# A change to a kernel

A Trainium2 kernel in raw Bass. Each change is traced through the code before it is run; then its result is given, and at the end why.

## The inputs

From the reference program:

~~~python
kernel_name = 'mk_flamingo_gated_d2_seqx_r8_4c889a'
~~~

The reference program's inputs, by name, type and shape:

~~~text
x: float32 [16, 128, 128]
ctx_1024: float32 [16, 128, 128]
mask_1x1xSxS2_bf1: bool [1, 1, 128, 128]
g_xattn: float32 [2]
g_ffn: float32 [2]
L0_xattn_wq: float32 [128, 128]
L0_xattn_wk: float32 [128, 128]
L0_xattn_wv: float32 [128, 128]
L0_xattn_wo: float32 [128, 128]
L0_xattn_wb1: float32 [64, 1]
L0_xattn_wb2: float32 [128, 64]
L0_xattn_wg1: float32 [64, 8]
L0_xattn_wg2: float32 [8, 64]
L0_ffn_router_w: float32 [8, 128]
L0_ffn_gate_w: float32 [8, 128, 256]
L0_ffn_gate_b: float32 [8, 256]
L0_ffn_up_w: float32 [8, 128, 256]
L0_ffn_up_b: float32 [8, 256]
L0_ffn_down_w: float32 [8, 256, 128]
L0_ffn_down_b: float32 [8, 128]
L1_xattn_Wq: float32 [128, 128]
L1_xattn_bq: float32 [128]
L1_xattn_Wk: float32 [128, 128]
L1_xattn_bk: float32 [128]
L1_xattn_Wv: float32 [128, 128]
L1_xattn_bv: float32 [128]
L1_xattn_Wp: float32 [128, 128]
L1_xattn_bp: float32 [128]
L1_ffn_Wg: float32 [128, 8]
L1_ffn_W1: float32 [8, 128, 256]
L1_ffn_W2: float32 [8, 256, 128]
~~~

## The kernel

This version passes the check below. Parts that the changes do not touch are left out, as marked.

~~~python
import concourse.bass as bass
from concourse import mybir
from contextlib import ExitStack
P = 128
NB = 16
D = 128
H = 16
DH = D // H
HQ = 4
HID = 64
NCH = 4
TPC = NB // NCH
CH = TPC * P
NE = 8
FF = 256
NF = FF // P
CAP = NB * P // NE
EPS = 1e-5
MASKED = -1e30
THRESHOLD_STEPS = 15
C_IDENT, C_BLOCK, C_SUM16, C_TRI16 = 0, 128, 256, 384
C_HEAD, C_QUAD, C_GROUP, C_KEY, C_END = 512, 528, 532, 536, 544
W_Q0, W_K0, W_V0, W_O0, W_Q1, W_K1, W_V1, W_P1 = range(8)
class Count:
    def __init__(self, engine, semaphore):
        self.engine, self.semaphore, self.base, self.k = engine, semaphore, 0, 0
    def done(self, instruction):
        self.k += 1
        return instruction.then_inc(self.semaphore, 1)
    def wait(self):
        self.engine.wait_ge(self.semaphore, self.base + self.k)
    def enter(self, index, per):
        self.start, self.base, self.k = self.base + self.k, self.base + self.k + index * per, 0
        self.per = per
    def leave(self, iterations):
        assert self.k == self.per, (self.k, self.per)
        self.base, self.k = self.start + iterations * self.per, 0
def build(nc, i, out):
    fp32, bf16, i32, fp32r = mybir.dt.float32, mybir.dt.bfloat16, mybir.dt.int32, mybir.dt.float32r
    ALU, ACT, AX = mybir.AluOpType, mybir.ActivationFunctionType, mybir.AxisListType
    ctx = ExitStack()
    with ctx:
        def sb(name, shape, dt=fp32):
            return ctx.enter_context(nc.sbuf_tensor(name, shape, dt))
        def sem(name):
            return ctx.enter_context(nc.semaphore(name))
# ... lines 47 to 65 left out
        SPLIT = 2
# ... lines 67 to 94 left out
        SPLITS = [(gate_w, gate_hi, gate_lo), (up_w, up_hi, up_lo), (w1, w1_hi, w1_lo)]
# ... lines 96 to 125 left out
        elog = sb("elog", [P, NB, NE])
        em = sb("em", [P, NB])
        one_row = sb("one_row", [1, P])
        xn_d = big[:, 0:NB * P].rearrange("p (t n) -> p t n", t=NB)
        xnT_d = big[:, NB * P:2 * NB * P].rearrange("p (c n) -> p c n", c=NCH)
        ql = big[:, 2 * NB * P:3 * NB * P].rearrange("p (c h d) -> p c h d", c=NCH, h=TPC * H)
        lo = big[:, 3 * NB * P:].rearrange("p (c h d) -> p c h d", c=NCH, h=TPC * H)
        qnT = hid[:, 0:NCH, :]
        loT = hid[:, NCH:2 * NCH, :]
        probs = sb("probs", [P, NE, NB])
        pS, ind, ind2, scan = (ctxT[:, 3 * CH + n * P:3 * CH + (n + 1) * P] for n in range(4))
        thr = sb("thr", [P, 1], i32)
        cand = sb("cand", [P, 3], i32)
# ... lines 139 to 150 left out
        ps = ctx.enter_context(nc.psum_tensor("ps", [P, 8, 512], fp32))
        def bank(n, parts=TPC):
            return ps[:, n, :].rearrange("p (t n) -> p t n", t=parts)
# ... lines 154 to 161 left out
        def square(n):
            return w[:, n * D:(n + 1) * D]
# ... lines 164 to 166 left out
        base_hidden, base_out, set_up, tanh_g = sem("base_hidden"), sem("base_out"), sem("set_up"), sem("tanh_g")
        w_hi, w_lo, ln_lo = sem("w_hi"), sem("w_lo"), sem("ln_lo")
        ln_var, ln_rstd, ln_xn, ln_T, ln_Ts, ln_all = (
            sem(n) for n in ("ln_var", "ln_rstd", "ln_xn", "ln_T", "ln_Ts", "ln_all"))
        a_q, a_k, a_v, a_qs, a_ks, a_vs = (sem(n) for n in ("a_q", "a_k", "a_v", "a_qs", "a_ks", "a_vs"))
        a_hid, a_gelu, a_gate, a_tanh, a_qg = (sem(n) for n in ("a_hid", "a_gelu", "a_gate", "a_tanh", "a_qg"))
# ... lines 173 to 179 left out
        d_q, d_qsh, d_qe, d_qinv, d_qn, d_qT, d_qTs, d_num, d_o, d_oT, d_oTs, d_y, d_x = (
            sem(n) for n in ("d_q", "d_qsh", "d_qe", "d_qinv", "d_qn", "d_qT", "d_qTs", "d_num", "d_o", "d_oT", "d_oTs",
                             "d_y", "d_x"))
        e_logit, e_shift, e_exp, e_p, e_pT, e_cnt, e_tot, e_ties, e_tie_tot, e_sel, e_selT, e_gated = (
            sem(n) for n in ("e_logit", "e_shift", "e_exp", "e_p", "e_pT", "e_cnt", "e_tot", "e_ties",
                             "e_tie_tot", "e_sel", "e_selT", "e_gated"))
        c_shift, c_exp, c_biased = sem("c_shift"), sem("c_exp"), sem("c_biased")
# ... lines 187 to 189 left out
        PARTS = [big[:, k * CH:(k + 1) * CH] for k in range(2 * NE)] + [
            m[:, 2 * k:2 * k + 2].rearrange(r, n=P) for m, r in (
                (w1, "p e (u n) -> p (e u) n"), (down_w, "p e f n -> p (e f) n")) for k in range(NE // 2)]
        def part(n):
            p = PARTS[n % len(PARTS)]
            return p.rearrange("p (t n) -> p t n", t=TPC) if len(p.shape) == 2 else p
        N_X, N_W, N_FFN = 16, 9 * 16, 7 * 16
        LN_D, LN_E, PAIRS = 2 * NCH, 3 * NCH, NCH // 2
        @block.sync
        def _(sp):
            sp.dma_start(cst[:, :], i["cst"]).then_inc(ld_w, 16)
            sp.dma_start(x[:, :, :], i["x"].rearrange("b p d -> p b d")).then_inc(ld_x, 16)
            sp.dma_start(w[:, :], i["w"]).then_inc(ld_w, 16)
            sp.dma_start(wg1[:, :, :], i["wg1"]).then_inc(ld_w, 16)
            sp.dma_start(wg2[:, :, :], i["wg2"]).then_inc(ld_w, 16)
            sp.dma_start(wb[:, :], i["wb"]).then_inc(ld_w, 16)
            sp.dma_start(rows[:, :], i["rows"].broadcast_to([P, 4 * D + 4])).then_inc(ld_w, 16)
            sp.dma_start(mask_u8[:, :, :], i["mask"]).then_inc(ld_w, 16)
            sp.dma_start(routers[:, :, :], i["routers"]).then_inc(ld_w, 16)
            sp.dma_start(down_b[:, :], i["down_b"]).then_inc(ld_w, 16)
            sp.dma_start(ctxT[:, :], i["ctxT"]).then_inc(ld_ctx, 16)
            sp.dma_start(gate_w[:, :, :], i["gate_w"].rearrange("e d f -> d e f")).then_inc(ld_ffn, 16)
            sp.dma_start(up_w[:, :, :], i["up_w"].rearrange("e d f -> d e f")).then_inc(ld_ffn, 16)
            sp.dma_start(down_w[:, :, :, :], i["down_w"].rearrange("e (f p) d -> p e f d", p=P)).then_inc(ld_ffn, 16)
            sp.dma_start(ffn_b[:, 0], i["gate_b"].rearrange("p (e f) -> p e f", e=NE)).then_inc(ld_ffn, 16)
            sp.dma_start(ffn_b[:, 1], i["up_b"].rearrange("p (e f) -> p e f", e=NE)).then_inc(ld_ffn, 16)
            sp.dma_start(w1[:, :, :], i["w1"].rearrange("e d f -> d e f")).then_inc(ld_ffn, 16)
            sp.dma_start(w2[:, :, :, :], i["w2"].rearrange("e (f p) d -> p e f d", p=P)).then_inc(ld_ffn, 16)
            sp.dma_start(ctxT_c[:, :], i["ctxT"][:, 0:CH]).then_inc(ld_ctx_c, 16)
            with sp.Fori(1, NCH) as c:
                sp.wait_ge(d_v, c)
                sp.dma_start(ctxT_c[:, :], i["ctxT"][:, bass.ds(c * CH, CH)]).then_inc(ld_ctx_c, 16)
            with sp.Fori(0, NCH) as c:
                sp.wait_ge(e_x, c + 1)
                sp.dma_start(out.rearrange("b p d -> p b d")[:, bass.ds(c * TPC, TPC), :],
                             x[:, bass.ds(c * TPC, TPC), :]).then_inc(stored, 16)
            sp.wait_ge(stored, 16 * NCH)
        @block.gpsimd
        def _(pool):
            step = Count(pool, pool_step)
            step.done(nc.gpsimd.memset(minus_half[:, :], -0.5))
            nc.gpsimd.memset(v_st[:, :, :, :], 0.0).then_inc(pool_step, 1)
            step.k += 1
            step.wait()
            step.done(nc.gpsimd.memset(v_st[:, :, :, DH:DH + 1], 1.0))
            step.wait()
            def layer_norm(k, slot, n=TPC):
                pool.wait_ge(ln_var, k + 1)
                nc.gpsimd.tensor_tensor(rstd[:, slot:slot + n], var_eps[:, slot:slot + n], minus_half[:, 0:n],
                                        ALU.pow).then_inc(ln_rstd, 1)
            def low_weights(first, m):
                full, high, low = SPLITS[m]
                for e in range(0, NE, SPLIT):
                    pool.wait_ge(w_hi, first + e // SPLIT + 1)
                    nc.gpsimd.tensor_tensor(low[:, e:e + SPLIT], full[:, e:e + SPLIT], high[:, e:e + SPLIT],
                                            ALU.subtract).then_inc(w_lo, 1)
            for c in range(NCH):
                layer_norm(c, c % 2 * TPC)
                if c >= NCH - 2:
                    low_weights((c - (NCH - 2)) * NE // SPLIT, c - (NCH - 2))
            pool.wait_ge(ld_w, N_W)
            def prepare(b, s):
                def expand(result, source, select):
                    nc.gpsimd.tensor_tensor(
                        result[:, s], source[:, bass.ds(b * P, P)].unsqueeze(1).broadcast_to([P, HQ, P]),
                        select.unsqueeze(2).broadcast_to([P, HQ, P]), ALU.mult).then_inc(b_prep, 1)
                expand(q_st, qg_all, group_sel)
                expand(k_bd, k_all, quad_sel)
                expand(k_st, k_all, group_sel)
                expand(q_bd, qg_all, quad_sel)
                if not isinstance(b, int):
                    pool.wait_ge(b_av, b - 1)
                nc.gpsimd.tensor_copy(v_st[:, s, :, 0:DH], v_all[:, b]).then_inc(b_prep, 1)
            pool.wait_ge(a_qg, 1)
            pool.wait_ge(a_ks, 1)
            pool.wait_ge(a_vs, 1)
            pool.wait_ge(w_lo, 2 * NE // SPLIT)
            prepare(0, 0)
            prepare(1, 1)
            pool.wait_ge(a_qg, NCH)
            pool.wait_ge(a_ks, NCH)
            pool.wait_ge(a_vs, NCH)
            with pool.Fori(1, NB // 2) as g:
                for s in range(2):
                    b = 2 * g + s
                    pool.wait_ge(b_st, 2 * b - 2)
                    prepare(b, s)
            tt = nc.gpsimd.tensor_tensor
            def then(instruction):
                step.done(instruction)
                step.wait()
            def all_keys(a):
                return a.unsqueeze(2).broadcast_to([P, TPC * H, DH])
            def keys_1(c):
                pool.wait_ge(d_kmax, c + 1)
                tt(kl[:, :, :], kl[:, :, :], all_keys(km[:, :]), ALU.subtract).then_inc(d_ksh, 1)
            def keys_2(c):
                pool.wait_ge(d_ke, c + 1)
                then(tt(half_k[:, :, 0:4], kl[:, :, 0:4], kl[:, :, 4:8], ALU.add))
                then(tt(half_k[:, :, 0:2], half_k[:, :, 0:2], half_k[:, :, 2:4], ALU.add))
                tt(km[:, :].unsqueeze(2), half_k[:, :, 0:1], half_k[:, :, 1:2], ALU.add).then_inc(d_ksum, 1)
                pool.wait_ge(d_kinv, c + 1)
                tt(kl[:, :, :], kl[:, :, :], all_keys(km[:, :]), ALU.mult).then_inc(d_kn, 1)
# ... lines 293 to 305 left out
            for c in range(NCH):
                pool.wait_ge(d_qinv, c + 1)
                tt(ql[:, c], ql[:, c], all_keys(qm[:, c]), ALU.mult).then_inc(d_qn, 1)
            low_weights(2 * NE // SPLIT, 2)
            for pair in range(PAIRS):
                layer_norm(LN_E + pair, 2 * pair * TPC, 2 * TPC)
            for c in range(NCH):
                tok = slice(c * CH, (c + 1) * CH)
                pool.wait_ge(ln_Ts, 3 * NCH + c + 1)
                pool.wait_ge(ln_all, NCH + c + 1)
                tt(xn_lo[:, tok], xnT_d[:, c, :], xn_hi[:, tok], ALU.subtract).then_inc(ln_lo, 1)
        @block.vector
        def _(dve):
# ... lines 319 to 349 left out
            def normalised(k, slot, tile, result, n=TPC):
                dve.wait_ge(ln_rstd, k + 1)
                for t in range(n):
                    nc.vector.tensor_scalar(result[:, t, :], x[:, tile + t, :], mv[:, slot + t, 0:1],
                                            rstd[:, slot + t:slot + t + 1], ALU.subtract, ALU.mult).then_inc(ln_xn, 1)
            def layer_norm(k, q, tile):
                variances(q * TPC, tile)
                if k >= 2:
                    dve.wait_ge(ln_T, k - 1)
                normalised(k, q * TPC, tile, xn[:, q])
            LN_STEPS = TPC + 6
            layer_norm(0, 0, 0)
            layer_norm(1, 1, TPC)
            for c in range(NCH):
                dve.wait_ge(a_k, c + 1)
                nc.vector.tensor_scalar(k_all[:, c * CH:(c + 1) * CH], ps[:, 2, :], kscale[:, 0:1], None,
                                        ALU.mult).then_inc(a_ks, 1)
                if c + 2 < NCH:
# ... lines 368 to 371 left out
            def maximum(b, s, g):
                dve.wait_ge(b_sn, 4 * b + g + 1)
                nc.vector.tensor_reduce(nmax[:, s, HQ * g:HQ * (g + 1)], bank(g % 2), AX.X, ALU.max,
                                        negate=True).then_inc(b_max, 1)
            def normalise(b):
                dve.wait_ge(b_nat, b + 1)
                av = ps[:, 7, :].rearrange("p (h d) -> p h d", h=H)
                step.done(nc.vector.tensor_scalar(rsum[:, :], av[:, :, DH], visible[:, 1:2], None, ALU.add))
                step.wait()
                step.done(nc.vector.reciprocal(rinv[:, :], rsum[:, :]))
                step.wait()
                nc.vector.tensor_tensor(ao[:, :].rearrange("p (a j d) -> p a j d", a=HQ, j=HQ), ps[:, 7, :].rearrange(
                    "p (a j d) -> p a j d", a=HQ, j=HQ)[:, :, :, 0:DH], rinv[:, :].rearrange(
                    "p (a j) -> p a j", a=HQ).unsqueeze(3).broadcast_to([P, HQ, HQ, DH]), ALU.mult).then_inc(b_ao, 1)
            def residual(b):
                dve.wait_ge(b_y, b + 1)
                nc.vector.scalar_tensor_tensor(x[:, b, :], ps[:, 7, P:2 * P], tg[:, 0:1], x[:, b, :],
                                               ALU.mult, ALU.add).then_inc(b_x, 1)
            def slot(b, s, last=False):
                if not isinstance(b, int) or b >= 2:
                    residual(b - 2)
                normalise(b - 1)
                if not last:
                    maximum(b + 1, 1 - s, 0)
                    maximum(b + 1, 1 - s, 1)
                    maximum(b + 1, 1 - s, 2)
                    maximum(b + 1, 1 - s, 3)
# ... lines 399 to 415 left out
            def wide(a):
                return a.unsqueeze(2).broadcast_to([P, TPC, NE])
            keys = key.unsqueeze(1).broadcast_to([P, TPC, NE])
            def then(instruction):
                step.done(instruction)
                step.wait()
            def router_1(c, logit_bank):
                dve.wait_ge(c_logit, c + 1)
                lg = ps[:, logit_bank, 0:TPC * NE].rearrange("p (t e) -> p t e", t=TPC)
                then(nc.vector.tensor_reduce(rm[:, :], lg, AX.X, ALU.max))
                nc.vector.tensor_tensor(logit[:, :, :], lg, wide(rm[:, :]), ALU.subtract).then_inc(c_shift, 1)
            def router_2(c):
                dve.wait_ge(c_exp, c + 1)
                then(nc.vector.tensor_reduce(rm[:, :], r1[:, :, :], AX.X, ALU.add))
                then(nc.vector.reciprocal(rm2[:, :], rm[:, :]))
                then(nc.vector.tensor_tensor(logit[:, :, :], r1[:, :, :], wide(rm2[:, :]), ALU.mult))
                then(nc.vector.tensor_reduce(rm[:, :], logit[:, :, :], AX.X, ALU.max))
                then(nc.vector.tensor_tensor(r1[:, :, :], logit[:, :, :], wide(rm[:, :]), ALU.is_equal))
                then(nc.vector.tensor_tensor(r2[:, :, :], r1[:, :, :], keys, ALU.mult))
                then(nc.vector.tensor_reduce(rm[:, :], r2[:, :, :], AX.X, ALU.max))
                then(nc.vector.tensor_tensor(sel1[:, :, :], r2[:, :, :], wide(rm[:, :]), ALU.is_equal))
            def router_3():
                then(nc.vector.scalar_tensor_tensor(r1[:, :, :], sel1[:, :, :], -2.0, logit[:, :, :], ALU.mult, ALU.add))
                then(nc.vector.tensor_reduce(rm[:, :], r1[:, :, :], AX.X, ALU.max))
                then(nc.vector.tensor_tensor(r2[:, :, :], r1[:, :, :], wide(rm[:, :]), ALU.is_equal))
                then(nc.vector.tensor_tensor(r1[:, :, :], r2[:, :, :], keys, ALU.mult))
                then(nc.vector.tensor_reduce(rm[:, :], r1[:, :, :], AX.X, ALU.max))
                then(nc.vector.tensor_tensor(r2[:, :, :], r1[:, :, :], wide(rm[:, :]), ALU.is_equal))
                then(nc.vector.tensor_tensor(r1[:, :, :], sel1[:, :, :], r2[:, :, :], ALU.add))
            def router_4(c):
                then(nc.vector.tensor_tensor(r2[:, :, :], r1[:, :, :], logit[:, :, :], ALU.mult))
                then(nc.vector.tensor_reduce(rm[:, :], r2[:, :, :], AX.X, ALU.add))
                then(nc.vector.tensor_scalar(rm2[:, :], rm[:, :], 1e-9, None, ALU.add))
                then(nc.vector.reciprocal(rm[:, :], rm2[:, :]))
                nc.vector.tensor_tensor(wexp[:, :, :], r2[:, :, :], wide(rm[:, :]), ALU.mult).then_inc(c_w, 1)
                dve.wait_ge(c_w, c + 1)
            ROUTER_STEPS = 1 + 8 + 7 + 4
            def product(e, c, f):
                n = NF * e + f
                dve.wait_ge(c_silu, c * NE * NF + n + 1)
                dve.wait_ge(c_up, c * NE * NF + n + 1)
                nc.vector.scalar_tensor_tensor(hT[:, e % 2, f, :], ps[:, 2 + f, :], ffn_b[:, 1, e, f:f + 1],
                                               silu[:, f, :], ALU.add, ALU.mult).then_inc(c_h, 1)
            def weigh(e, c):
                dve.wait_ge(c_down, c * NE + e + 1)
                step.wait()
                for t in range(TPC):
                    part, share = ps[:, 4 + e % 2, t * P:(t + 1) * P], wexp[:, t, e:e + 1]
                    if e == 0:
                        step.done(nc.vector.tensor_scalar(acc[:, 0, t, :], part, share, None, ALU.mult))
                    else:
                        step.done(nc.vector.scalar_tensor_tensor(acc[:, 0, t, :], part, share, acc[:, 0, t, :],
                                                                 ALU.mult, ALU.add))
            def biased_keys(c):
                dve.wait_ge(d_k, c + 1)
                nc.vector.tensor_tensor(kl[:, :, :].rearrange("p (t h) d -> p t (h d)", t=TPC), bank(7),
                                        rows[:, D:2 * D].unsqueeze(1).broadcast_to([P, TPC, D]), ALU.add).then_inc(d_kb, 1)
                dve.wait_ge(d_kb, c + 1)
                nc.vector.tensor_reduce(km[:, :], kl[:, :, :], AX.X, ALU.max).then_inc(d_kmax, 1)
            def biased_values(c):
                dve.wait_ge(d_v, c + 1)
                nc.vector.tensor_tensor(vl[:, :, 0:D], bank(6), rows[:, 2 * D:3 * D].unsqueeze(1).broadcast_to([P, TPC, D]),
                                        ALU.add).then_inc(d_vs, 1)
            def key_values(c):
                dve.wait_ge(d_kv, c + 1)
                for a in range(2):
                    kv = ps[:, 7 - a, :].rearrange("p (t n) -> p t n", t=2)
                    two = bass.ds(c * TPC + 2 * a, 2)
                    step.done(nc.vector.tensor_tensor(kvd[:, two, 0:D], kv[:, :, 0:D],
                                                      block_mask.unsqueeze(1).broadcast_to([P, 2, D]), ALU.mult))
                    last = nc.vector.tensor_tensor(kvd[:, two, D:D + H], kv[:, :, D:D + 1].broadcast_to([P, 2, H]),
                                                   head_sel.unsqueeze(1).broadcast_to([P, 2, H]), ALU.mult)
                    if a == 0:
                        step.done(last)
                last.then_inc(d_kvd, 1)
            def low_tokens(c):
                tok = bass.ds(c * CH, CH)
                dve.wait_ge(ln_Ts, NCH + c + 1)
                dve.wait_ge(ln_all, c + 1)
                nc.vector.tensor_tensor(xn_lo[:, tok], xnT[:, 0, :], xn_hi[:, tok], ALU.subtract).then_inc(ln_lo, 1)
            EXPERT_STEPS = NE * TPC + 3 + 1
            def variances_d(c):
                variances(c * TPC, c * TPC)
            def normalised_d(c):
                tiles = slice(c * TPC, (c + 1) * TPC)
                normalised(LN_D + c, c * TPC, c * TPC, xn_d[:, tiles])
# ... lines 502 to 567 left out
            def queries(c):
                dve.wait_ge(d_q, c + 1)
                logits = ps[:, 2 * c + 1, :].rearrange("p (h d) -> p h d", h=TPC * H)
                then(nc.vector.tensor_reduce(qm[:, c], logits, AX.X, ALU.max))
                nc.vector.tensor_tensor(ql[:, c], logits, qm[:, c].unsqueeze(2).broadcast_to([P, TPC * H, DH]),
                                        ALU.subtract).then_inc(d_qsh, 1)
            def query_sums(c):
                dve.wait_ge(d_qe, c + 1)
                then(nc.vector.tensor_reduce(qm[:, c], ql[:, c], AX.X, ALU.add))
                nc.vector.reciprocal(qm[:, c], qm[:, c]).then_inc(d_qinv, 1)
# ... lines 578 to 599 left out
            for pair in range(PAIRS):
                two = slice(2 * pair * TPC, 2 * (pair + 1) * TPC)
                normalised(LN_E + pair, two.start, two.start, xn_d[:, two], 2 * TPC)
            dve.wait_ge(e_logit, NCH)
            lgt = ps[:, 7, 0:NB * NE].rearrange("p (t e) -> p t e", t=NB)
            then(nc.vector.tensor_reduce(em[:, :], lgt, AX.X, ALU.max))
            nc.vector.tensor_tensor(elog[:, :, :], lgt, em[:, :].unsqueeze(2).broadcast_to([P, NB, NE]),
                                    ALU.subtract).then_inc(e_shift, 1)
            dve.wait_ge(e_exp, 1)
            then(nc.vector.tensor_reduce(em[:, :], elog[:, :, :], AX.X, ALU.add))
            then(nc.vector.reciprocal(em[:, :], em[:, :]))
# ... lines 611 to 645 left out
            def over_experts(a):
                return a.rearrange("p e t -> p t e")
            def wide(a):
                return a.unsqueeze(1).broadcast_to([P, NE, NB])
# ... lines 650 to 678 left out
        def _(act):
            act.wait_ge(ld_w, N_W)
            nc.scalar.activation(base_h[:, :], wb[:, D:D + 1], ACT.Gelu, scale=5.545177444479562).then_inc(base_hidden, 1)
            def high_weights(m, e):
                full, high, _ = SPLITS[m]
                nc.scalar.activation(high[:, e:e + SPLIT], full[:, e:e + SPLIT], ACT.Copy).then_inc(w_hi, 1)
            def transposed(k, result, n, high=None):
                act.wait_ge(ln_T, k + 1)
                nc.scalar.activation(result, ps[:, n, :], ACT.Copy).then_inc(ln_Ts, 1)
                if high is not None:
                    nc.scalar.activation(xn_hi[:, high], ps[:, n, :], ACT.Copy).then_inc(ln_all, 1)
            def values(c):
                act.wait_ge(a_v, c + 1)
                nc.scalar.activation(v_all[:, c * TPC:(c + 1) * TPC].rearrange("p t h d -> p t (h d)"), bank(3),
                                     ACT.Copy).then_inc(a_vs, 1)
            def queries(c):
                act.wait_ge(a_q, c + 1)
                if c >= 2:
                    act.wait_ge(a_qg, c - 1)
                nc.scalar.activation(qT[:, c % 2, :], ps[:, 1, :], ACT.Copy).then_inc(a_qs, 1)
            values(0)
            transposed(0, xnT[:, 0, :], 7)
            queries(0)
            for c in range(NCH):
                for n in range(2 * HQ):
                    act.wait_ge(a_hid, 2 * HQ * c + n + 1)
                    nc.scalar.activation(hid[:, n, :], ps[:, 4 + n % 3, :], ACT.Gelu).then_inc(a_gelu, 1)
                    if c + 1 < NCH:
                        if n == 2:
                            transposed(c + 1, xnT[:, (c + 1) % 2, :], 7)
                        elif n == 5:
                            queries(c + 1)
                if c + 1 < NCH:
                    values(c + 1)
                if c == 1 or c == 2:
                    act.wait_ge(ld_ffn, N_FFN)
                    for e in range(0, NE, SPLIT):
                        high_weights(c - 1, e)
                act.wait_ge(a_gate, c + 1)
                nc.scalar.activation(gate[:, c % 2, :], ps[:, 0, :], ACT.Tanh).then_inc(a_tanh, 1)
            nc.scalar.activation(tg[:, :], rows[:, 4 * D:4 * D + 4], ACT.Tanh).then_inc(tanh_g, 1)
            def probabilities(b, half):
                act.wait_ge(b_st, 2 * b + half + 1)
                nc.scalar.activation(pT[:, 8 * half:8 * half + 8, :].rearrange("p (a h) n -> p a (h n)", a=2),
                                     ps[:, 2 + 2 * half:4 + 2 * half, :], ACT.Exp).then_inc(b_exp, 1)
            def attended(b):
                act.wait_ge(b_av, b + 1)
                nc.scalar.activation(avT[:, :], ps[:, 6, :], ACT.Copy).then_inc(b_avs, 1)
            def output(b):
                act.wait_ge(b_aoT, b + 1)
                nc.scalar.activation(aoT[:, :], ps[:, 7, 0:P], ACT.Copy).then_inc(b_aoTs, 1)
            act.wait_ge(w_lo, NE // SPLIT)
            probabilities(0, 0)
            probabilities(0, 1)
            with act.Fori(1, NB) as b:
                attended(b - 1)
                probabilities(b, 0)
                probabilities(b, 1)
                output(b - 1)
            transposed(NCH, xnT[:, 0, :], 0, bass.ds(0, CH))
            attended(NB - 1)
            output(NB - 1)
            def routed(c):
                act.wait_ge(c_shift, c + 1)
                nc.scalar.activation(r1[:, :, :], logit[:, :, :], ACT.Exp).then_inc(c_exp, 1)
            def weights_T(c, n):
                act.wait_ge(c_wT, c + 1)
                nc.scalar.activation(wT[:, :], ps[0:NE, n, :], ACT.Copy).then_inc(c_wTs, 1)
            def activate(c, e):
                for f in range(NF):
                    n = c * NE * NF + NF * e + f
                    act.wait_ge(c_gate, n + 1)
                    if e or not isinstance(c, int) or c:
                        act.wait_ge(c_h, n - NF + 1)
                    nc.scalar.activation(silu[:, f, :], ps[:, f, :], ACT.Silu, bias=ffn_b[:, 0, e, f:f + 1]).then_inc(c_silu, 1)
            def experts(c, last=False):
                for e in range(NE):
                    if e + 1 < NE:
                        activate(c, e + 1)
                    elif not last:
                        activate(c + 1, 0)
                    if last and e in (2, 4, 6):
                        transposed(LN_D + e // 2 - 1, xnT_d[:, e // 2 - 1, :], 7)
                    if e == 1:
                        weights_T(c, 6)
                    elif e == 2 and not last:
                        transposed(NCH + 1 + c, xnT[:, 0, :], 7, bass.ds(CH * (c + 1), CH))
                    elif e == 4:
                        act.wait_ge(d_ksh, c + 1)
                        nc.scalar.activation(kl[:, :, :], kl[:, :, :], ACT.Exp).then_inc(d_ke, 1)
                        if not last:
                            routed(c + 1)
            routed(0)
            activate(0, 0)
            with act.Fori(0, NCH - 1) as c:
                experts(c)
            experts(NCH - 1, last=True)
            def query_exponentials(c):
                act.wait_ge(d_qsh, c + 1)
                nc.scalar.activation(ql[:, c], ql[:, c], ACT.Exp).then_inc(d_qe, 1)
            query_exponentials(0)
            transposed(LN_D + NCH - 1, xnT_d[:, NCH - 1, :], 6)
            for c in range(1, NCH):
                query_exponentials(c)
            for e in range(0, NE, SPLIT):
                high_weights(2, e)
            for c in range(NCH):
                act.wait_ge(d_qT, c + 1)
                nc.scalar.activation(qnT[:, c, :], ps[:, 2 * c, :], ACT.Copy).then_inc(d_qTs, 1)
            for c in range(NCH):
                act.wait_ge(d_oT, c + 1)
                nc.scalar.activation(loT[:, c, :], ps[:, 2 * c, :], ACT.Copy).then_inc(d_oTs, 1)
            for c in range(NCH):
                transposed(3 * NCH + c, xnT_d[:, c, :], 2 * c, slice(c * CH, (c + 1) * CH))
            act.wait_ge(e_shift, 1)
            nc.scalar.activation(elog[:, :, :], elog[:, :, :], ACT.Exp).then_inc(e_exp, 1)
            for c in range(NCH):
                for e in range(NE + 1):
                    if e < NE:
                        for f in range(NF):
                            act.wait_ge(e_h, (c * NE + e) * NF + f + 1)
                            if c * NE + e >= 2:
                                act.wait_ge(e_down, c * NE + e - 1)
                            nc.scalar.activation(hT[:, e % 2, f, :], ps[:, 2 * (e % 2) + f, :], ACT.Gelu).then_inc(e_gelu, 1)
                    if e:
                        act.wait_ge(e_down, c * NE + e)
                        if c == 0 and e == 1:
                            act.wait_ge(ln_lo, 2 * NCH)
                        n = c * NE + e - 1
                        if n >= len(PARTS):
                            act.wait_ge(e_acc, n - len(PARTS) + 1)
                        nc.scalar.activation(part(n), bank(4 + n % 2), ACT.Copy).then_inc(e_part, 1)
        @block.tensor
        def _(pe):
            mm, tr = nc.tensor.matmul, nc.tensor.transpose
            pe.wait_ge(ld_w, N_W)
            pe.wait_ge(base_hidden, 1)
            mm(ps[:, 0, 0:1], wb[:, 0:D], base_h[:, :], start=True, stop=True).then_inc(base_out, 1)
            pe.wait_ge(set_up, 2)
            def transpose_chunk(k, tiles, n):
                pe.wait_ge(ln_xn, TPC * (k + 1))
                for t in range(TPC):
                    last = tr(ps[:, n, t * P:(t + 1) * P], tiles[:, t, :], ident)
                last.then_inc(ln_T, 1)
            def keys_and_values(c):
                tok = c * CH
                if c:
                    pe.wait_ge(a_ks, c)
                mm(ps[:, 2, :], square(W_K0), ctxT[:, tok:tok + CH], start=True, stop=True).then_inc(a_k, 1)
                if c:
                    pe.wait_ge(a_vs, c)
                for t in range(TPC):
                    last = mm(ps[:, 3, t * P:(t + 1) * P], ctxT[:, tok + t * P:tok + (t + 1) * P], square(W_V0),
                              start=True, stop=True)
                last.then_inc(a_v, 1)
            def tokens_T(c):
                if c:
                    pe.wait_ge(ln_Ts, c)
                transpose_chunk(c, xn[:, c % 2], 7)
            def queries(c):
                pe.wait_ge(ln_Ts, c + 1)
                if c:
                    pe.wait_ge(a_qs, c)
                mm(ps[:, 1, :], square(W_Q0), xnT[:, c % 2, :], start=True, stop=True).then_inc(a_q, 1)
            pe.wait_ge(ld_ctx, 16)
            keys_and_values(0)
            tokens_T(0)
            queries(0)
            for c in range(NCH):
                pe.wait_ge(a_qs, c + 1)
                for n in range(2 * HQ):
# ... lines 850 to 853 left out
                    if c + 1 < NCH:
                        if n == 2:
                            tokens_T(c + 1)
                        elif n == 5:
                            queries(c + 1)
                if c + 1 < NCH:
# ... lines 860 to 869 left out
            pe.wait_ge(a_ks, NCH)
            def route(tokens_T, r, n, ready, first=0):
                for t in range(TPC):
                    last = mm(ps[:, n, (first + t) * NE:(first + t + 1) * NE], tokens_T[:, t * P:(t + 1) * P], routers[:, r, :],
                              start=True, stop=True)
                last.then_inc(ready, 1)
            def scores(b, s, g):
                if g == 0:
                    pe.wait_ge(b_prep, 5 * b + 2)
                n = 4 * b + g
                if not isinstance(n, int) or n >= 2:
                    pe.wait_ge(b_max, n - 1)
                mm(ps[:, g % 2, :], q_st[:, s, g, :],
                   k_bd[:, s].rearrange("p j m -> p (j m)"), start=True, stop=False)
                mm(ps[:, g % 2, :], ident_b[:, :], mask_b[:, 0, :].unsqueeze(1).broadcast_to([P, HQ, P]),
                   start=False, stop=True).then_inc(b_sn, 1)
            def scores_T(b, s, g):
                if g == 0:
                    pe.wait_ge(b_prep, 5 * b + 4)
                    pe.wait_ge(b_max, 4 * b + 4)
                if g % 2 == 0 and (not isinstance(b, int) or b >= 1):
                    pe.wait_ge(b_exp, 2 * b + g // 2 - 1)
                mm(ps[:, 2 + g, :], k_st[:, s, g, :],
# ... lines 893 to 901 left out
            def attend(b, s):
                pe.wait_ge(b_prep, 5 * b + 5)
                pe.wait_ge(b_exp, 2 * b + 2)
                for a in range(HQ):
                    for j in range(HQ):
                        last = mm(ps[32 * j:32 * j + 32, 6, a * P:(a + 1) * P], v_st[:, s, HQ * a + j, :],
                                  pT[:, HQ * a + j, :], start=True, stop=True)
                last.then_inc(b_av, 1)
            def natural(b):
                pe.wait_ge(b_avs, b + 1)
                if not isinstance(b, int) or b >= 1:
                    pe.wait_ge(b_x, b)
                for a in range(HQ):
                    last = tr(ps[:, 7, a * P:(a + 1) * P], avT[:, a * P:(a + 1) * P], ident)
                last.then_inc(b_nat, 1)
            def out_T(b):
                pe.wait_ge(b_ao, b + 1)
                tr(ps[:, 7, 0:P], ao[:, :], ident).then_inc(b_aoT, 1)
            def project(b):
                pe.wait_ge(b_aoTs, b + 1)
                mm(ps[:, 7, P:2 * P], aoT[:, :], square(W_O0), start=True, stop=True).then_inc(b_y, 1)
# ... lines 923 to 954 left out
            natural(NB - 1)
            pe.wait_ge(ln_Ts, NCH + 1)
            route(xnT[:, 0, :], 0, 5, c_logit)
            out_T(NB - 1)
            project(NB - 1)
            def split_product(out, weights_hi, weights_lo, tok):
                mm(out, weights_lo, xn_hi[:, tok], start=True, stop=False)
                mm(out, weights_hi, xn_lo[:, tok], start=False, stop=False)
                return mm(out, weights_hi, xn_hi[:, tok], start=False, stop=True)
            pe.wait_ge(ld_ffn, N_FFN)
            pe.wait_ge(w_lo, 2 * NE // SPLIT)
            def gate_up(c, e):
                tok = bass.ds(c * CH, CH)
                if e == 0:
                    pe.wait_ge(ln_lo, c + 1)
                for f in range(NF):
                    cols = slice(f * P, (f + 1) * P)
                    n = c * NE * NF + e * NF + f
                    if e or not isinstance(c, int) or c:
                        pe.wait_ge(c_silu, n - NF + 1)
                        pe.wait_ge(c_h, n - NF + 1)
                    split_product(ps[:, f, :], gate_hi[:, e, cols], gate_lo[:, e, cols], tok).then_inc(c_gate, 1)
                    split_product(ps[:, 2 + f, :], up_hi[:, e, cols], up_lo[:, e, cols], tok).then_inc(c_up, 1)
            def down(c, e):
                pe.wait_ge(c_h, (c * NE + e + 1) * NF)
                for t in range(TPC):
                    for f in range(NF):
                        last = mm(ps[:, 4 + e % 2, t * P:(t + 1) * P], hT[:, e % 2, f, t * P:(t + 1) * P],
                                  down_w[:, e, f, :], start=(f == 0), stop=(f == NF - 1))
                last.then_inc(c_down, 1)
            def weights_T(c, n):
                pe.wait_ge(c_w, c + 1)
                for t in range(TPC):
                    last = tr(ps[0:NE, n, t * P:(t + 1) * P], wexp[:, t, :], ident)
                last.then_inc(c_wT, 1)
            def experts(c, last=False):
                for e in range(NE):
                    if e + 1 < NE:
                        gate_up(c, e + 1)
                    elif not last:
                        gate_up(c + 1, 0)
                    down(c, e)
                    if e == 1:
# ... lines 998 to 1002 left out
                        done.then_inc(d_k, 1)
                    elif e == 2:
                        pe.wait_ge(c_wTs, c + 1)
                        for t in range(TPC):
# ... lines 1007 to 1010 left out
                        if not last:
                            transpose_chunk(NCH + 1 + c, xn[:, 0], 7)
                    elif e == 3:
                        if not last:
                            pe.wait_ge(ln_Ts, NCH + 2 + c)
                            pe.wait_ge(c_biased, c + 1)
                            route(xnT[:, 0, :], 0, 6, c_logit)
                    elif e == 4:
                        if not last:
                            pe.wait_ge(c_shift, c + 2)
# ... lines 1021 to 1025 left out
                        done.then_inc(d_v, 1)
                    if last and e in (2, 4, 6):
                        if e > 2:
                            pe.wait_ge(ln_Ts, LN_D + e // 2 - 1)
                        chunk = e // 2 - 1
                        transpose_chunk(LN_D + chunk, xn_d[:, chunk * TPC:(chunk + 1) * TPC], 7)
                    if e == (7 if last else 6):
                        if last:
                            pe.wait_ge(ln_Ts, LN_D + NCH - 1)
                        pe.wait_ge(d_kn, c + 1)
                        pe.wait_ge(d_vs, c + 1)
# ... lines 1037 to 1046 left out
            for c in range(NCH):
                if c == 2:
                    pe.wait_ge(c_x, 1)
                if c == NCH - 1:
                    transpose_chunk(LN_D + c, xn_d[:, c * TPC:(c + 1) * TPC], 2 * c)
                pe.wait_ge(ln_Ts, LN_D + c + 1)
                for t in range(TPC):
                    col = ps[:, 2 * c + 1, t * P:(t + 1) * P]
                    mm(col, one_row[:, :], rows[0:1, 0:D], start=True, stop=False)
                    last = mm(col, xnT_d[:, c, t * P:(t + 1) * P], square(W_Q1), start=False, stop=True)
                last.then_inc(d_q, 1)
            for c in range(NCH):
                pe.wait_ge(d_qn, c + 1)
                for t in range(TPC):
                    last = tr(ps[:, 2 * c, t * P:(t + 1) * P], ql[:, c, t * H:(t + 1) * H].rearrange("p h d -> p (h d)"),
                              ident)
                last.then_inc(d_qT, 1)
            for c in range(NCH):
                pe.wait_ge(d_qTs, c + 1)
                for t in range(TPC):
                    q_tile = qnT[:, c, t * P:(t + 1) * P]
                    mm(ps[:, 2 * c + 1, t * P:(t + 1) * P], q_tile, kvd[:, c * TPC + t, 0:D], start=True, stop=True)
                    last = mm(ps[:, 2 * c, t * H:(t + 1) * H], q_tile, kvd[:, c * TPC + t, D:D + H], start=True, stop=True)
                last.then_inc(d_num, 1)
            for c in range(NCH):
                pe.wait_ge(d_o, c + 1)
                for t in range(TPC):
                    last = tr(ps[:, 2 * c, t * P:(t + 1) * P], lo[:, c, t * H:(t + 1) * H].rearrange("p h d -> p (h d)"),
                              ident)
                last.then_inc(d_oT, 1)
            for c in range(NCH):
                pe.wait_ge(d_oTs, c + 1)
                for t in range(TPC):
                    tok, col = slice(t * P, (t + 1) * P), ps[:, 2 * c + 1, t * P:(t + 1) * P]
                    mm(col, qnT[:, c, tok], square(W_P1), start=True, stop=False)
                    mm(col, loT[:, c, tok], square(W_P1), start=False, stop=False)
                    last = mm(col, one_row[:, :], rows[0:1, 3 * D:4 * D], start=False, stop=True)
                last.then_inc(d_y, 1)
            for c in range(NCH):
                transpose_chunk(3 * NCH + c, xn_d[:, c * TPC:(c + 1) * TPC], 2 * c)
            for c in range(NCH):
                pe.wait_ge(ln_Ts, 3 * NCH + c + 1)
                route(xnT_d[:, c, :], 1, 7, e_logit, c * TPC)
            def threshold_count(n):
                pe.wait_ge(e_cnt, n + 1)
                mm(ps[:, 6, 0:3], sum16, cnt[:, :], start=True, stop=True).then_inc(e_tot, 1)
            def choice_step(n):
                if n < THRESHOLD_STEPS:
                    threshold_count(n)
                elif n == THRESHOLD_STEPS:
                    pe.wait_ge(e_ties, 1)
                    mm(ps[:, 6, 0:1], sum16, cnt[:, 0:1], start=True, stop=True)
                    mm(ps[:, 6, 1:2], tri16, cnt[:, 1:2], start=True, stop=True).then_inc(e_tie_tot, 1)
                elif n == THRESHOLD_STEPS + 1:
                    pe.wait_ge(e_sel, 1)
                    tr(ps[:, 7, 0:P], selT[:, :], ident).then_inc(e_selT, 1)
            def first(n):
                c, e = n // NE, n % NE
                if n == 0:
                    pe.wait_ge(w_lo, 3 * NE // SPLIT)
                if e == 0:
                    pe.wait_ge(ln_lo, NCH + c + 1)
                for f in range(NF):
                    cols = slice(f * P, (f + 1) * P)
                    if n >= 2:
                        pe.wait_ge(e_gelu, (n - 2) * NF + f + 1)
                    split_product(ps[:, 2 * (e % 2) + f, :], w1_hi[:, e, cols], w1_lo[:, e, cols],
                                  slice(c * CH, (c + 1) * CH)).then_inc(e_h, 1)
            def second(n):
                c, e = n // NE, n % NE
                pe.wait_ge(e_gelu, (n + 1) * NF)
                if n >= 2:
                    pe.wait_ge(e_part, n - 1)
                for t in range(TPC):
                    for f in range(NF):
                        last = mm(ps[:, 4 + e % 2, t * P:(t + 1) * P], hT[:, e % 2, f, t * P:(t + 1) * P],
                                  w2[:, e, f, :], start=(f == 0), stop=(f == NF - 1))
                last.then_inc(e_down, 1)
            first(0)
            for n in range(NCH * NE):
                if n > 1:
                    choice_step(n - 2)
                if n + 1 < NCH * NE:
                    first(n + 1)
                if n == 1:
                    pe.wait_ge(e_p, 1)
                    tr(ps[:, 7, 0:P], probs[:, :, :].rearrange("p e t -> p (e t)"), ident).then_inc(e_pT, 1)
                second(n)
def kernel(**inputs):
    import numpy as np
    import concourse.bacc as bacc
    from concourse.bass_utils import run_bass_kernel_spmd
    def a(name):
        return np.asarray(inputs[name])
    f = np.float32
    cst = np.zeros((P, C_END), f)
    r = np.arange(P)
    cst[:, C_IDENT:C_IDENT + P] = np.eye(P)
    cst[:, C_BLOCK:C_BLOCK + P] = r[:, None] // DH == r[None, :] // DH
    cst[:, C_SUM16:C_SUM16 + P] = r[:, None] // NB == r[None, :] // NB
    cst[:, C_TRI16:C_TRI16 + P] = (r[:, None] // NB == r[None, :] // NB) & (r[:, None] < r[None, :])
    cst[:, C_HEAD:C_HEAD + H] = r[:, None] // DH == np.arange(H)[None, :]
    cst[:, C_QUAD:C_QUAD + HQ] = (r[:, None] % 32) // DH == np.arange(HQ)[None, :]
    cst[:, C_GROUP:C_GROUP + HQ] = r[:, None] // 32 == np.arange(HQ)[None, :]
    cst[:, C_KEY:C_KEY + NE] = NE - np.arange(NE)[None, :]
    wg1 = np.zeros((P, 2 * HQ, P), f)
    wg2 = np.zeros((P, 2, 32), f)
    for g in range(HQ):
        for j in range(HQ):
            wg1[32 * g + DH * j:32 * g + DH * (j + 1), 2 * g + j // 2, HID * (j % 2):HID * (j % 2 + 1)] = a("L0_xattn_wg1").T
    for j in range(HQ):
        wg2[HID * (j % 2):HID * (j % 2 + 1), j // 2, DH * j:DH * (j + 1)] = a("L0_xattn_wg2").T
    squares = ["L0_xattn_wq", "L0_xattn_wk", "L0_xattn_wv", "L0_xattn_wo", "L1_xattn_Wq", "L1_xattn_Wk", "L1_xattn_Wv", "L1_xattn_Wp"]
    mask = a("mask_1x1xSxS2_bf1")[0, 0].view(np.uint8)
    def blocks(b):
        return b.reshape(NE, NF, P).transpose(2, 0, 1).reshape(P, NE * NF)
    data = {
        "cst": cst,
# ... lines 1165 to 1185 left out
    for name, value in data.items():
        value = np.ascontiguousarray(value)
        arrays[f"in_{name}"] = value
        aps[name] = nc.dram_tensor(f"in_{name}", value.shape, mybir.dt.from_np(value.dtype), kind="ExternalInput").ap()
    out = nc.dram_tensor("out", (NB, P, D), mybir.dt.float32, kind="ExternalOutput").ap()
# ... lines 1191 to 1194 left out
~~~

## The check

Each version is built for the chip and then run in the instruction-level simulator with its race detector on. The run must end, and the outputs must be finite and agree with the reference within bounds. A version can fail by a data race, a semaphore race, a deadlock, NaN or inf, wrong values, a read of memory that it has not written, or a refusal by the build. The simulator fills memory that was never written with NaN and refuses most reads of bytes that still belong to an earlier tile.

## Change 1, to the kernel above

~~~diff
--- before.py
+++ after.py
@@ -245,8 +245,8 @@
                                             ALU.subtract).then_inc(w_lo, 1)
             for c in range(NCH):
                 layer_norm(c, c % 2 * TPC)
-                if c >= NCH - 2:
-                    low_weights((c - (NCH - 2)) * NE // SPLIT, c - (NCH - 2))
+            for m in range(2):
+                low_weights(m * NE // SPLIT, m)
             pool.wait_ge(ld_w, N_W)
             def prepare(b, s):
                 def expand(result, source, select):
@@ -788,10 +788,10 @@
             for c in range(NCH):
                 act.wait_ge(d_oT, c + 1)
                 nc.scalar.activation(loT[:, c, :], ps[:, 2 * c, :], ACT.Copy).then_inc(d_oTs, 1)
-            for c in range(NCH):
-                transposed(3 * NCH + c, xnT_d[:, c, :], 2 * c, slice(c * CH, (c + 1) * CH))
-            act.wait_ge(e_shift, 1)
-            nc.scalar.activation(elog[:, :, :], elog[:, :, :], ACT.Exp).then_inc(e_exp, 1)
+            def front(c, n):
+                transposed(3 * NCH + c, xnT_d[:, c, :], n, slice(c * CH, (c + 1) * CH))
+            front(0, 0)
+            front(1, 2)
             for c in range(NCH):
                 for e in range(NE + 1):
                     if e < NE:
@@ -802,12 +802,17 @@
                             nc.scalar.activation(hT[:, e % 2, f, :], ps[:, 2 * (e % 2) + f, :], ACT.Gelu).then_inc(e_gelu, 1)
                     if e:
                         act.wait_ge(e_down, c * NE + e)
-                        if c == 0 and e == 1:
-                            act.wait_ge(ln_lo, 2 * NCH)
                         n = c * NE + e - 1
                         if n >= len(PARTS):
                             act.wait_ge(e_acc, n - len(PARTS) + 1)
                         nc.scalar.activation(part(n), bank(4 + n % 2), ACT.Copy).then_inc(e_part, 1)
+                        if n == 0:
+                            front(2, 6)
+                        elif n == 1:
+                            front(3, 7)
+                        elif n == 3:
+                            act.wait_ge(e_shift, 1)
+                            nc.scalar.activation(elog[:, :, :], elog[:, :, :], ACT.Exp).then_inc(e_exp, 1)
         @block.tensor
         def _(pe):
             mm, tr = nc.tensor.matmul, nc.tensor.transpose
@@ -1082,11 +1087,10 @@
                     mm(col, loT[:, c, tok], square(W_P1), start=False, stop=False)
                     last = mm(col, one_row[:, :], rows[0:1, 3 * D:4 * D], start=False, stop=True)
                 last.then_inc(d_y, 1)
-            for c in range(NCH):
-                transpose_chunk(3 * NCH + c, xn_d[:, c * TPC:(c + 1) * TPC], 2 * c)
-            for c in range(NCH):
-                pe.wait_ge(ln_Ts, 3 * NCH + c + 1)
-                route(xnT_d[:, c, :], 1, 7, e_logit, c * TPC)
+            def tokens_T(c, n):
+                transpose_chunk(3 * NCH + c, xn_d[:, c * TPC:(c + 1) * TPC], n)
+            tokens_T(0, 0)
+            tokens_T(1, 2)
             def threshold_count(n):
                 pe.wait_ge(e_cnt, n + 1)
                 mm(ps[:, 6, 0:3], sum16, cnt[:, :], start=True, stop=True).then_inc(e_tot, 1)
@@ -1124,11 +1128,21 @@
                 last.then_inc(e_down, 1)
             first(0)
             for n in range(NCH * NE):
-                if n > 1:
-                    choice_step(n - 2)
+                if n > 4:
+                    choice_step(n - 5)
                 if n + 1 < NCH * NE:
                     first(n + 1)
-                if n == 1:
+                if n == 0:
+                    tokens_T(2, 6)
+                elif n == 1:
+                    tokens_T(3, 7)
+                elif n == 2:
+                    for c in range(NCH):
+                        pe.wait_ge(ln_Ts, 3 * NCH + c + 1)
+                        if c == NCH - 1:
+                            pe.wait_ge(ln_all, 2 * NCH)
+                        route(xnT_d[:, c, :], 1, 7, e_logit, c * TPC)
+                elif n == 4:
                     pe.wait_ge(e_p, 1)
                     tr(ps[:, 7, 0:P], probs[:, :, :].rearrange("p e t -> p (e t)"), ident).then_inc(e_pT, 1)
                 second(n)
~~~

### Trace

1. The diff in order:
 - Pool, first hunk: `low_weights` for m = 0 and 1 moves after all four `layer_norm` calls; touches `w_hi`, `w_lo`, `ln_var`, `ln_rstd`.
 - Scalar, second hunk: four `transposed(3 * NCH + c, ...)` from banks 0, 2, 4, 6 become `front(0, 0)`, `front(1, 2)`; the `elog` Exp leaves this place.
 - Scalar, third hunk: `act.wait_ge(ln_lo, 2 * NCH)` is deleted; `front(2, 6)` after n = 0, `front(3, 7)` after n = 1, the Exp after n = 3.
 - Tensor, first hunk: four `transpose_chunk` calls and four `route` calls become `tokens_T(0, 0)` and `tokens_T(1, 2)`.
 - Tensor, second hunk: `choice_step(n - 5)` from n = 5; `tokens_T(2, 6)` at n = 0, `tokens_T(3, 7)` at n = 1, routing into bank 7 at n = 2, the `probs` transpose at n = 4.

2. Pool move. First indices are 0 and 8 // 2 = 4, so `w_hi` waits are 1..4 and 5..8 as before, and `w_lo` still reaches 8 in the same order. The only new delay is behind `layer_norm(3)`, needing `ln_var` 4. Scalar's high copies run at c = 1 and c = 2 and wait only for `ld_ffn`; its first `w_lo` wait follows the whole chunk loop. No printed line makes `ln_var` depend on `w_lo`. The vector lines are partly left out, but nothing printed forms a cycle.

3. Can the new order deadlock? Tensor, n = 0: `first(1)`, `tokens_T(2, 6)`, `second(0)` with `e_gelu` 2. Scalar gives gelu 0 and 1, then waits `e_down` 1, copies part 0, runs `front(2, 6)`, whose `ln_T` 15 came before `second(0)`. n = 1: `first(2)` needs `e_gelu` 1 and 2, then `tokens_T(3, 7)`, `second(1)` needs `e_part`? The guard is n >= 2, so no. Scalar reaches `front(3, 7)` after `e_down` 2. n = 2: `first(3)` needs `e_gelu` 3 and 4; routing needs `ln_Ts` 16 and `ln_all` 8, both from `front(3, 7)`, already reachable. n = 4: tensor waits `e_p`; the Exp needs `e_down` 4 from `second(3)` and `e_shift`, which follows routing. A middle trip, n = 8, waits `ln_lo` 6 through `first(8)` issued at n = 7; Pool can supply it. Last trip n = 31 calls `choice_step(26)`, above 16, so all 17 steps have run. The printed lines show no cycle.

4. Bank 0: `tokens_T(0, 0)` writes it, `front(0, 0)` reads it twice (into `xnT_d` and `xn_hi`). `first(0)` overwrites banks 0 and 1. It waits `ln_lo` NCH + 1 = 5. Pool's increment to `ln_lo` 5 follows waits on `ln_Ts` 13 and `ln_all` 5, and `ln_all` 5 is the second read of bank 0. Ordered through Pool.

5. Bank 2: `tokens_T(1, 2)` writes it; `front(1, 2)` reads it twice, signalling `ln_Ts` 14 and `ln_all` 6. The next tensor write is `first(1)`, with e = 1, f = 0, into `ps[:, 2 * (e % 2) + f, :]`, that is bank 2. What orders it after the two reads? In `first(1)` the `w_lo` wait is for n == 0 only, the `ln_lo` wait for e == 0 only, the `e_gelu` wait for n >= 2 only. So `first(1)` waits for nothing. The last tensor wait before it is `ln_lo` 5, which by step 4 reaches only `ln_all` 5, a point between `front(0, 0)` and `front(1, 2)` on Scalar. Neither `ln_Ts` 14 nor `ln_all` 6 is waited on by the tensor queue until routing at n = 2.

6. Was this covered before? The removed `route` loop waited `ln_Ts` 13, 14, 15, 16 before `first(0)`. Scalar is a strict FIFO, and `ln_Ts` 16 came after both reads of bank 2. Those waits left with the removed block. Could another signal stand in? `e_h` and `e_gelu` do not reach it: `first(1)` precedes `second(0)`, the first place where `e_gelu` is waited. Pool's subtract for `ln_lo` 5 may give Scalar time, but time is not an order. The Trainium skill's PSUM page says a TensorE write beside another engine's read in the same bank and quadrant must be semaphore guarded, and collides even at other addresses. This is an unordered write after read in bank 2.

7. The deleted `ln_lo` wait. `part(n)` for n = 0..3 is `big` columns 0 to 2048, the `xn_d` chunks; n = 4..7 is columns 2048 to 4096, the `xnT_d` chunks. Parts 0 and 1 follow `front(0)` and `front(1)` on Scalar, and part 2 and part 3 follow `front(3, 7)`, so the transposes that read `xn_d` are finished. Part 4 overwrites `xnT_d` chunk 0: Pool's read of it is `ln_lo` 5, waited by `first(0)`, and Scalar has waited `e_down`. Ordered.

8. Part 5 overwrites `xnT_d` chunk 1, which Pool reads in `tt(xn_lo[:, tok], xnT_d[:, c, :], xn_hi[:, tok], ALU.subtract)` before `ln_lo` 6. Scalar waits `e_down` 6, from `second(5)`; before that tensor has issued only up to `first(6)`. The wait for `ln_lo` 6 is in `first(8)`, issued at n = 7. So no printed chain joins Pool's chunk 1 read to part 5, and likewise chunks 2 and 3 to parts 6 and 7. A left-out vector line could join them, so this is second to step 5.

9. Remaining banks. `tokens_T(2, 6)` reuses bank 6 after `d_oTs` 4. `tokens_T(3, 7)` waits `ln_xn` 64, the last normalised tiles; the vector reader of bank 7's `d_y` is in left-out lines. Routing in bank 7 waits `ln_all` 8, so both reads of `front(3, 7)` are over. The `probs` transpose into bank 7 waits `e_p`, and `choice_step(0)` at n = 5 writes bank 6 after `ln_all` 8. These rest in part on left-out vector lines, that reader among them.

10. Weighing. The bank 2 write of `first(1)` against Scalar's reads in `front(1, 2)` rests wholly on printed tensor, Scalar and Pool lines, and is met first. The `xnT_d` reuse by parts 5 to 7 comes later and is of the same kind. Values may well come out right in simulated time, since Pool's subtract and six matmuls delay `first(1)`, but the detector asks for an order. The forecast is a data race, found in PSUM bank 2.

Verdict before the run: it fails with a data race (chance of passing: 6 in 100).

### Result

The version failed with a data race.

~~~text
PsumBankConflict: PSUM bank conflict (core 0): PE WRITE(ps) and the earlier Activation READ(ps) both use PSUM bank 2, partitions 0-31, and nothing orders them: the earlier instruction is Activation instruction #230 and engine PE is only synchronized with Activation instructions through #228.
Prior Instruction I-2161 : ACT Activation out=[dt.float32r@xn_hi_set+512:[[2048, 128], [1, 512]]] in=[dt.float32@ps_set+1024:[[4096, 128], [1, 512]], 0, 1, 0] func=ActivationFunctionType.Copy  update:S[ln_all]++1
Current Instruction I-3868 :  PE Matmult out=[dt.float32@ps_set+1024:[[4096, 128], [1, 512]]] in=[dt.float32r@xn_hi_set:[[2048, 128], [1, 512]], dt.float32r@gate_lo_set+256:[[2048, 128], [1, 128]]] start_tensor_calc=True stop_tensor_calc=False tile_size=(128, 128) tile_position=(0, 0) 
~~~

## Trying a fix

Step 5 holds: Activation #230, the `ln_all` 6 copy from bank 2, against `first(1)`'s matmul; #228 is `ln_all` 5. Step 8's `ln_lo` gap also needs closing. Step 9 errs: routing waits `ln_all` 8 only at c = 3, after three writes into bank 7.

~~~diff
--- before.py
+++ after.py
@@ -804,4 +804,6 @@
                         act.wait_ge(e_down, c * NE + e)
                         n = c * NE + e - 1
+                        if n == 4:
+                            act.wait_ge(ln_lo, 2 * NCH)
                         if n >= len(PARTS):
                             act.wait_ge(e_acc, n - len(PARTS) + 1)
@@ -1111,4 +1113,6 @@
                 if e == 0:
                     pe.wait_ge(ln_lo, NCH + c + 1)
+                elif n == 1:
+                    pe.wait_ge(ln_all, NCH + 2)
                 for f in range(NF):
                     cols = slice(f * P, (f + 1) * P)
@@ -1138,8 +1142,7 @@
                     tokens_T(3, 7)
                 elif n == 2:
+                    pe.wait_ge(ln_all, 2 * NCH)
                     for c in range(NCH):
                         pe.wait_ge(ln_Ts, 3 * NCH + c + 1)
-                        if c == NCH - 1:
-                            pe.wait_ge(ln_all, 2 * NCH)
                         route(xnT_d[:, c, :], 1, 7, e_logit, c * TPC)
                 elif n == 4:
~~~

`first(1)` now follows both bank 2 reads, all four routes follow `front(3, 7)`, and part 4 onward follows Pool's reads of `xnT_d`. The awaited copies need only tensor work issued earlier, and Pool's eighth `ln_lo` needs only `front(3, 7)`, so no cycle appears. The remaining risk is a left-out vector reader that the former wait for `ln_xn` 64 before `first(0)` also ordered. That seems unlikely, so a pass is expected. Chance of passing: 87 in 100.

The patched version passed the check.

The pass confirms that the three waits together give the order that the detector asks for, without a deadlock; no run tested a hunk alone, and the patched version was not run on a chip. It cures the fault. The overlap of `first(1)` with `front(1, 2)` is given up, and part 4 waits longer than its own bytes need.

"three writes into bank 7": three routes of four matmuls each. "needs only `front(3, 7)`": Pool's queue first needs `low_weights` and the subtractions for `ln_lo` 5 to 7. The remark on a vector reader rested on left-out lines.

## Why change 1 failed

The rule is that accesses by two different engines to one PSUM bank and quadrant need an order between them; here TensorE's write had to follow Scalar's last read of bank 2. It comes from the Trainium skill's PSUM page, by which such a collision can end a run on a chip with an error and wrong data (not run). Before the change the `route` loop stood ahead of `first(0)`, so its waits covered Scalar's reads of banks 0, 2 and 4, which the experts reuse.

The trace in hindsight. Steps 5 and 6 decided it, and the run bears them out. Step 9 is false in "Routing in bank 7 waits `ln_all` 8, so both reads of `front(3, 7)` are over": that held for the route of c = 3 alone. The routes for c = 0, 1, 2 waited only `ln_Ts` 13, 14, 15, and `first(3)` adds just `e_gelu` 4, which Scalar issues before `front(3, 7)`. This missed fault was never reported, since the run stopped at bank 2; the patched version puts `ln_all` 8 ahead of the loop.

Step 8's gap is closed in the patched version by the wait for `ln_lo` 8 before part 4. No run showed that gap as a fault, and left-out vector lines bear on it, as on step 9's bank 7 reader.

To carry over. When a block of waits before a PSUM writer is moved later, list for each bank the next TensorE write and the wait that covers the last read by another engine. Read a wait guarded by a loop index as covering only that trip and what follows it.
